# A change to a kernel

A Trainium2 kernel in raw Bass. Each change is traced through the code before it is run; then its result is given, and at the end why.

## The inputs

From the reference program:

~~~python
kernel_name = 'mk_seq_preln_d1_jaxref_r8_678c91'
~~~

The reference program's inputs, by name, type and shape:

~~~text
L0_attn_x: float32 [4, 512, 128]
L0_attn_wq: float32 [128, 128]
L0_attn_w_down: float32 [128, 64]
L0_attn_wk_up: float32 [64, 128]
L0_attn_wv_up: float32 [64, 128]
L0_attn_wo: float32 [128, 128]
L0_ffn_gate_w: float32 [8, 128]
L0_ffn_expert_bias: float32 [8]
L0_ffn_w1: float32 [8, 128, 352]
L0_ffn_w2: float32 [8, 352, 128]
L0_ffn_w3: float32 [8, 128, 352]
~~~

## The kernel

This version passes the check below. Parts that the changes do not touch are left out, as marked.

~~~python
from contextlib import ExitStack
import numpy as np
import concourse.bass as bass
from concourse import mybir
F32 = mybir.dt.float32
BF16 = mybir.dt.bfloat16
U32 = mybir.dt.uint32
I32 = mybir.dt.int32
ALU = mybir.AluOpType
ACT = mybir.ActivationFunctionType
AXX = mybir.AxisListType.X
P = 128
NB, T, E = 4, 512, 128
H = 16
# ... lines 15 to 18 left out
QT = T // P
NT = NB * QT
EPS = 1e-5
SCALE = 1.0 / float(np.sqrt(D))
# ... lines 23 to 25 left out
SHIFT_ROW = STEP * MASKS
ROWS = SHIFT_ROW + PARTS
BIG = 2.0 ** 126
HG = 4
NHG = H // HG
NU = NB * NHG
RING = 3
VR = 16
AUG = 32
NE, HID = 8, 352
# ... lines 36 to 44 stand in the diff
NM = len(UNITS)
def by_dimension(w):
    v = np.asarray(w).reshape(w.shape[0], H, D // 2, 2)
    own = v.transpose(0, 2, 3, 1).reshape(w.shape[0], E)
    swapped = v[..., ::-1].transpose(0, 2, 3, 1).reshape(w.shape[0], E)
    return np.stack([own, swapped], 1)
# ... lines 51 to 58 left out
def constants():
# ... lines 60 to 73 left out
    return {
        "c_rope": rope.reshape(P, 2 * T),
        "c_krows": np.tile(k_rows, (1, H)).astype(bf),
        "c_ones": np.ones((PARTS, H * T), np.float32).astype(bf),
        "c_qrows": np.tile(q_rows, (1, H)).astype(bf),
        "c_eye": np.eye(P, dtype=np.float32),
        "c_eye16": np.eye(P).astype(bf),
# ... lines 81 to 88 stand in the diff
    }
def build_block(nc, x, expert_bias, w1, w2, w3, out, l_wq, l_wkv, l_wo, l_gate,
                c_rope, c_krows, c_ones, c_qrows, c_eye, c_eye16, c_count, c_expert, c_table, c_dest, c_pad):
    ds = bass.ds
    with ExitStack() as ctx:
        def sb(name, shape, dt=F32):
            return ctx.enter_context(nc.sbuf_tensor(name, shape, dt))
        def ps(name, shape, dt=F32):
            return ctx.enter_context(nc.psum_tensor(name, shape, dt))
        def sem(name):
            return ctx.enter_context(nc.semaphore(name))
        q_dram = nc.dram_tensor("q_dram", (NB, PARTS, P, T), BF16, kind="Internal").ap()
        k_dram = nc.dram_tensor("k_dram", (NB, PARTS, P, T), BF16, kind="Internal").ap()
        rows_dram = nc.dram_tensor("rows_dram", ((NE + 1) * REGION, ROW), F32, kind="Internal").ap()
# ... lines 103 to 109 left out
        work = sb("work", [P, 8 * T])
# ... lines 111 to 114 left out
        attn = sb("attn", [P, QT, E])
# ... lines 116 to 121 left out
        eye = sb("eye", [P, P])
# ... lines 123 to 132 left out
        SR = PARTS * HG * QT
        shiftT = sb("shiftT", [SR, 2, P], BF16)
        inverse_sums = sb("inverse_sums", [P, QT, HG, 1])
        gwT = sb("gwT", [P, NE])
# ... lines 137 to 146 stand in the diff
        place = sb("place", [P, 2, QT], U32)
# ... lines 148 to 155 stand in the diff
        w13 = [place_of(w, 1)[:, 0:NE * HID].rearrange("p (e n) -> p e n", e=NE) for w in range(2)]
        w2_sb = place_of(0, 2)[:, 0:NE * 3 * E].rearrange("p (e j n) -> p e j n", e=NE, j=3)
        y_sb = place_of(0, 0).rearrange("p (k t e) -> p k t e", k=2, e=E)
        assert max(NE * HID, NE * 3 * E, 2 * NT * E) <= SEQ
        block_area, cut = place_of(1, 2), [0]
# ... lines 161 to 165 left out
        blk = of_block_area(4, ROW)
        blkT = of_block_area(2, P)
        gate = of_block_area(2, HID)
        hid = of_block_area(2, HID)
        hidT = of_block_area(2, HP)
        y_rows = of_block_area(4, E)
        where = of_block_area(4, 1).bitcast(U32)
        ps_a = ps("ps_a", [P, 2, T])
        ps_b = ps("ps_b", [P, 4, T])
        ps_o = ps("ps_o", [P, T])
# ... lines 176 to 185 left out
        half_set, rstd_done, xn_ready = sem("half_set"), sem("rstd_done"), sem("xn_ready")
        w_ready = sem("w_ready")
        xT_ps, xT_copied = sem("xT_ps"), sem("xT_copied")
        proj_done, rope_read = sem("proj_done"), sem("rope_read")
        q_step = sem("q_step")
        sum_done, part0_done, rest_done = sem("sum_done"), sem("part0_done"), sem("rest_done")
        part1_done, part2_done = sem("part1_done"), sem("part2_done")
        parts_saved = [[sem(f"q_saved{b}"), sem(f"k_saved{b}")] for b in range(NB)]
        group0_loaded = sem("group0_loaded")
        stack_loaded = [sem(f"stack_loaded{b}") for b in range(NB)]
        max_scores, max_read = sem("max_scores"), sem("max_read")
        shift_step = sem("shift_step")
        shift_loaded = [sem("shift_loaded0"), sem("shift_loaded1")]
        aug_filled = sem("aug_filled")
        scores_ready, exp_done, pv_done = sem("scores_ready"), sem("exp_done"), sem("pv_done")
        heads_copied, inv_done = sem("heads_copied"), sem("inv_done")
        bank_filled, bank_read = sem("bank_filled"), sem("bank_read")
        experts_loaded, pad_saved = sem("experts_loaded"), sem("pad_saved")
        stats2, moments2, var2, rstd2 = sem("stats2"), sem("moments2"), sem("var2"), sem("rstd2")
        xn2_ready, route_step, gate_exp = sem("xn2_ready"), sem("route_step"), sem("gate_exp")
# ... lines 206 to 211 stand in the diff
        up_done, gate_done, hid_done = sem("up_done"), sem("gate_done"), sem("hid_done")
        hidT_ps, hidT_copied, down_done, y_ready = sem("hidT_ps"), sem("hidT_copied"), sem("down_done"), sem("y_ready")
        y_sent = [sem(f"y_sent{k}") for k in range(4)]
        y_loaded = [sem(f"y_loaded{b}") for b in range(NB)]
        y_added, out_ready, out_saved = sem("y_added"), sem("out_ready"), sem("out_saved")
# ... lines 217 to 227 left out
        def _(sp):
            sp.dma_start(x_sb[:, tiles(0), :], x_tiles[:, tiles(0), :]).then_inc(x_loaded[0], 16)
            sp.dma_start(wkv, l_wkv).then_inc(wkv_loaded, 16)
            sp.dma_start(x_sb[:, tiles(1), :], x_tiles[:, tiles(1), :]).then_inc(x_loaded[1], 16)
# ... lines 232 to 270 left out
            for u in range(NU):
                load_shift(u)
                for c in range(2, 6):
                    b, w = chain_batch(c), c % 2
                    if u == SAVE_AFTER[c]:
                        for part in range(PARTS):
                            sp.wait_ge((part0_done, part1_done, part2_done)[part], c + 1)
                            save_part(b, w, part)
                    if u == LOAD_AFTER[c]:
                        if b >= RING:
                            sp.wait_ge(pv_done, QT * NHG * (b - RING + 1))
                        sp.wait_ge(parts_saved[b][w], 16 * PARTS)
                        load_stack(b, w, every, stack_loaded[b])
                if u == 0:
                    sp.dma_start(x_sb[:, tiles(3), :], x_tiles[:, tiles(3), :]).then_inc(x_loaded[3], 16)
                if u == 1:
                    mask_rows(2)
                    sp.dma_start(rows_dram[NE * REGION:NE * REGION + P, :], c_pad).then_inc(pad_saved, 16)
                if u == 2:
                    for dst, src in ((wo_sb[:], l_wo), (gwT[:], l_gate),
# ... lines 291 to 313 stand in the diff
                    sp.dma_start(y_sb[:, k, tiles(b), :], y_tok[k, :, tiles(b), :]).then_inc(y_loaded[b], 16)
            for b in range(NB):
                sp.wait_ge(out_ready, b + 1)
                sp.dma_start(out_tiles[:, tiles(b), :], x_sb[:, tiles(b), :]).then_inc(out_saved, 16)
            sp.wait_ge(out_saved, 16 * NB)
        @block.gpsimd
        def _(pool):
# ... lines 321 to 325 left out
            def normalise(b):
# ... lines 327 to 329 left out
                for j in range(QT):
                    t = b * QT + j
                    nc.gpsimd.tensor_scalar(xn[:, j], x_sb[:, t], moments[:, t, 0:1], rstd[:, t:t + 1],
                                            ALU.subtract, ALU.mult).then_inc(xn_ready, 1)
# ... lines 334 to 357 left out
            def second_deviation(b):
                pool.wait_ge(var2, b + 1)
                nc.gpsimd.tensor_tensor(rstd[:, 0:QT], veps[:, 0:QT], half[:], ALU.pow).then_inc(rstd2, 1)
            def second_norm(b):
                pool.wait_ge(rstd2, b + 1)
                if b:
                    pool.wait_ge(bank_filled, filled("turn", b - 1))
                    pool.wait_ge(rows_ready, 2 * QT * b)
                for j in range(QT):
                    nc.gpsimd.tensor_scalar(xn2[:, j], x_sb[:, b * QT + j, :], moments[:, j, 0:1], rstd[:, j:j + 1],
                                            ALU.subtract, ALU.mult).then_inc(xn2_ready, 1)
            def send_rows(b):
                pool.wait_ge(place_ready, b + 1)
                for j in range(QT):
                    for k in range(2):
                        pool.wait_ge(rows_ready, (b * QT + j) * 2 + k + 1)
                        nc.gpsimd.indirect_dma_start(
                            out=rows_dram, out_offset=bass.IndirectOffsetOnAxis(ap=place[:, k, j:j + 1], axis=0),
                            in_=rows[:, k, j, :], in_offset=None).then_inc(rows_sent, 16)
# ... lines 377 to 382 left out
            split(1)
            normalise(2)
            split(2)
            split(3)
# ... lines 387 to 398 stand in the diff
                nc.gpsimd.indirect_dma_start(
# ... lines 400 to 405 stand in the diff
            act.dma_start(w_proj[:, 0:2, :].rearrange("p i e -> p (i e)"), l_wq).then_inc(wq_loaded, 16)
            act.dma_start(rope[:].rearrange("p k t -> p (k t)"), c_rope).then_inc(rope_loaded, 16)
            act.dma_start(eye16[:], c_eye16).then_inc(eye16_loaded, 16)
            def copy_xT(b, bank):
# ... lines 410 to 415 left out
                nc.scalar.copy(xT[:, b % 2, :], bank).then_inc(xT_copied if b < 2 else bank_read, 1)
            def round_part0(c):
# ... lines 418 to 421 left out
                nc.scalar.copy(chain_parts(c)[:, 0], split_area[:, 2]).then_inc(part0_done, 1)
# ... lines 423 to 431 left out
            def exponential(p):
# ... lines 433 to 437 left out
                nc.scalar.activation(prob[:, v % 2, 2 * j:2 * j + 2, 0:n], ps_b2[:, j, :, 0:n], ACT.Exp,
                                     scale=SCALE).then_inc(exp_done, 1)
# ... lines 440 to 450 left out
            def scale_rows(b):
                act.wait_ge(xn2_ready, QT * (b + 1))
                act.wait_ge(route_step, STEPS_PER_ROUTE * b + STEPS_TO_SCORES)
                if b:
                    act.wait_ge(rows_sent, 16 * 2 * QT * b)
                for j in range(QT):
                    for k in range(2):
                        nc.scalar.activation(rows[:, k, j, 0:E], xn2[:, j], ACT.Copy,
                                             scale=picked[:, 0, k, j:j + 1]).then_inc(rows_ready, 1)
            def load_experts(b):
                act.wait_ge(pv_done, QT * NHG * (b + 1))
                if b == 1:
                    for w, src in enumerate((w1, w3)):
                        act.dma_start(w13[w], src.rearrange("e k n -> k e n")).then_inc(experts_loaded, 16)
                else:
                    for j, (j0, nj) in enumerate(HJ):
                        act.dma_start(w2_sb[0:nj, :, j, :], w2[:, j0:j0 + nj, :].rearrange("e k n -> k e n")).then_inc(experts_loaded, 16)
            copy_xT(0, ps_o[:])
            round_part0(0)
            copy_v(0)
            round_part1(0)
            copy_xT(1, ps_o[:])
# ... lines 473 to 479 stand in the diff
                    round_part0(n)
                elif what == "round1":
                    round_part1(n)
                elif what == "v":
                    copy_v(n)
                elif what == "scores":
# ... lines 486 to 488 left out
                elif what == "attn":
                    copy_bank("attn", n, attnT)
                elif what == "turn":
                    copy_bank("turn", n, xn2T)
                elif what == "gate exp":
                    exp_gate(n)
                elif what == "scale":
# ... lines 496 to 528 stand in the diff
                dve.wait_ge(x_loaded[b], 16)
                if b:
                    dve.wait_ge(moments_done, QT * b)
# ... lines 532 to 538 left out
                nc.vector.tensor_scalar(veps[:, tiles(b)], moments[:, tiles(b), 1], EPS, None, ALU.add).then_inc(var_done, 1)
            def norm(b):
# ... lines 541 to 543 left out
                for j in range(QT):
                    t = b * QT + j
                    nc.vector.tensor_scalar(xn[:, j], x_sb[:, t], moments[:, t, 0:1], rstd[:, t:t + 1],
                                            ALU.subtract, ALU.mult).then_inc(xn_ready, 1)
# ... lines 548 to 579 left out
            def split_maxima(u):
                own, done = negmax[:, u % 2], 4 * u
# ... lines 582 to 631 left out
            def second_norm(b):
                dve.wait_ge(rstd2, b + 1)
                dve.wait_ge(bank_filled, filled("turn", b - 1))
                dve.wait_ge(rows_ready, 2 * QT * b)
                for j in range(QT):
                    nc.vector.tensor_scalar(xn2[:, j], x_sb[:, b * QT + j, :], moments[:, j, 0:1], rstd[:, j:j + 1],
                                            ALU.subtract, ALU.mult).then_inc(xn2_ready, 1)
# ... lines 639 to 644 left out
            def choose(b):
# ... lines 646 to 667 left out
            def find_places(b):
# ... lines 669 to 673 left out
                nc.vector.tensor_tensor(expert[:, 1], expert[:, 1], added, ALU.add).then_inc(bank_read, 1)
# ... lines 675 to 678 left out
                dve.wait_ge(bank_read, filled("ranks", b))
            norm_stats(0)
            norm(0)
            dve.wait_ge(bank_filled, filled("wkv", 0))
            nc.vector.tensor_copy(w_proj[:, 2:5, :].rearrange("p i e -> p (i e)"), ps_m[:, 0:3 * E]).then_inc(bank_read, 1)
            norm_stats(1)
            dve.wait_ge(rope_loaded, 16)
            for b in range(2):
                if b == 1:
                    norm(1)
                    dve.wait_ge(sum_done, 1)
                for i in (2, 3):
                    rotate(b, i, split_area[:, i % 2])
# ... lines 692 to 698 stand in the diff
                    split_maxima(n)
                elif what == "shift":
                    copy_shiftT(n)
                elif what == "stats":
                    norm_stats(n)
                elif what == "project":
# ... lines 705 to 707 left out
                elif what == "out":
                    add_residual(n)
                elif what == "norm2" and n == NB - 1:
                    second_norm(n)
                elif what == "logits":
                    gate_input(n)
                elif what == "choose":
# ... lines 715 to 778 stand in the diff
                dve.wait_ge(y_added, b + 1)
                nc.vector.tensor_tensor(x_sb[:, tiles(b), :], x_sb[:, tiles(b), :], y_sb[:, 1, tiles(b), :], ALU.add).then_inc(out_ready, 1)
        @block.tensor
        def _(pe):
# ... lines 783 to 785 left out
            def turn_x(b):
# ... lines 787 to 794 left out
                for j in range(QT):
                    last = nc.tensor.transpose(bank[:, j * P:(j + 1) * P], xn[:, j, :], eye[:])
                last.then_inc(xT_ps if b < 2 else bank_filled, 1)
# ... lines 798 to 810 left out
            def project_v(b):
                take_bank("v", b)
                for j in range(QT):
                    last = nc.tensor.matmul(ps_m[:, j * P:(j + 1) * P], xT[:, b % 2, j * P:(j + 1) * P], w_proj[:, 4], start=True, stop=True)
# ... lines 815 to 819 left out
            def max_unit(m):
# ... lines 821 to 835 left out
                for a in range(nh):
                    h = HG * hg + a0 + a
                    last = nc.tensor.matmul(ps_a[:, m % 2, a * keys:(a + 1) * keys], qs(b, h, qt * P, P, SHIFT_ROW),
# ... lines 839 to 861 left out
            def values(v):
# ... lines 863 to 871 left out
                for a in range(HG):
                    c = (kt * H + HG * hg + a) * VR
                    last = nc.tensor.matmul(ps_o[a * AUG:(a + 1) * AUG, kt * P:T], v_aug[:, b % 2, c:c + AUG],
                                            prob[:, v % 2, a, 0:T - kt * P], start=kt == 0, stop=kt == QT - 1)
                last.then_inc(pv_done, 1)
            def turn_heads(u):
                pe.wait_ge(heads_copied, u + 1)
                take_bank("heads", u)
                for j in range(QT):
                    last = nc.tensor.transpose(ps_m[:, j * P:(j + 1) * P], heads_sb[:, u % 2, j * P:(j + 1) * P], eye[:])
                last.then_inc(bank_filled, 1)
            def turn_attn(b):
                take_bank("attn", b)
                for j in range(QT):
                    last = nc.tensor.transpose(ps_m[:, j * P:(j + 1) * P], attn[:, j, :], eye[:])
                last.then_inc(bank_filled, 1)
            def out_project(b):
# ... lines 889 to 891 left out
                for j in range(QT):
                    last = nc.tensor.matmul(ps_m[:, j * P:(j + 1) * P], attnT[:, j * P:(j + 1) * P], wo_sb[:], start=True, stop=True)
                last.then_inc(bank_filled, 1)
            def turn_xn2(b):
                pe.wait_ge(xn2_ready, QT * (b + 1))
                take_bank("turn", b)
                for j in range(QT):
                    last = nc.tensor.transpose(ps_m[:, j * P:(j + 1) * P], xn2[:, j, :], eye[:])
                last.then_inc(bank_filled, 1)
            def gate_logits(b):
                take_bank("logits", b)
                for j in range(QT):
                    last = nc.tensor.matmul(ps_m[:, j * NE:(j + 1) * NE], xn2T[:, j * P:(j + 1) * P], gwT[:], start=True, stop=True)
                last.then_inc(bank_filled, 1)
            def ranks(b):
# ... lines 907 to 913 left out
                for j in range(QT):
                    last = nc.tensor.matmul(ps_m[:, QT * NE:QT * NE + NE], count[:, 1], taken[:, j * NE:(j + 1) * NE],
                                            start=(j == 0), stop=(j == QT - 1))
                last.then_inc(bank_filled, 1)
            pe.wait_ge(wkv_loaded, 16)
            nc.tensor.matmul(ps_m[:, 0:3 * E], wkv[:, 0:E], wkv[:, E:4 * E], start=True, stop=True).then_inc(bank_filled, 1)
            pe.wait_ge(eye_loaded, 16)
            for b in range(2):
                turn_x(b)
# ... lines 923 to 929 stand in the diff
                    transpose_shift(n)
                elif what == "scores":
                    scores(n)
                elif what == "values":
                    values(n)
                elif what == "heads":
# ... lines 936 to 942 left out
                elif what == "attn":
                    turn_attn(n)
                elif what == "out":
                    out_project(n)
                elif what == "turn":
                    turn_xn2(n)
                elif what == "logits":
# ... lines 950 to 1001 stand in the diff
LOAD_AFTER = {2: 4, 3: 5, 4: 8, 5: 9}
def stages():
    at = [(4 * (u + 1), "shift", u) for u in range(NU)] + [(4 * (u + 3) + 2, "heads", u) for u in range(NU - 1)]
    at += [(2, "stats", 2), (12, "stats", 3)]
    for b, x, first, rounds, v in ((2, 5, (6, 7, 9, 10), (9, 11, 13, 15), 25), (3, 19, (20, 21, 23, 24), (23, 25, 27, 29), 41)):
        at += [(x, "x", b), (v, "v", b)] + [(g, "project", 4 * b + i) for i, g in enumerate(first)]
        c = 2 + 2 * (b - 2)
        at += [(rounds[0], "round0", c), (rounds[1], "round1", c), (rounds[2], "round0", c + 1), (rounds[3], "round1", c + 1)]
    chain = ("attn", "out", "norm2", "turn", "logits", "gate exp", "choose", "scale", "ranks")
# ... lines 1011 to 1021 stand in the diff
        left = MAX_PER_STEP[kt] if s < NU else 0
        v = g - 2 * QT
        def maximum(more):
            nonlocal m
            if more:
                order.append(("max", m))
                m += 1
        maximum(left)
        order += [(what, n) for when, what, n in at if when == g]
        for j in range(2):
            if v >= 0:
                order.append(("scores", 2 * v + j))
            maximum(left > 1 + j)
        if v >= 1:
            order.append(("values", v - 1))
            if v % QT == 0:
                order.append(("gather", v // QT - 1))
        maximum(left > 3)
# ... lines 1040 to 1050 stand in the diff
STACK_DMAS = 16 * (PARTS + PARTS * PARTS)
STEPS_PER_ROUTE, STEPS_TO_SCORES = 18, 12
_PLAIN = ["L0_attn_x", "L0_ffn_expert_bias", "L0_ffn_w1", "L0_ffn_w2", "L0_ffn_w3"]
_LAID_OUT = ["L0_attn_wq", "L0_attn_w_down", "L0_attn_wk_up", "L0_attn_wv_up", "L0_attn_wo", "L0_ffn_gate_w"]
def kernel(**inputs):
# ... lines 1056 to 1059 left out
    for name in _PLAIN:
        a = np.ascontiguousarray(inputs[name])
        arrays[name] = a
        args.append(nc.dram_tensor(name, a.shape, mybir.dt.from_np(a.dtype), kind="ExternalInput").ap())
# ... lines 1064 to 1072 left out
~~~

## The check

Each version is built for the chip and then run in the instruction-level simulator with its race detector on. The run must end, and the outputs must be finite and agree with the reference within bounds. A version can fail by a data race, a semaphore race, a deadlock, NaN or inf, wrong values, a read of memory that it has not written, or a refusal by the build. The simulator fills memory that was never written with NaN and refuses most reads of bytes that still belong to an earlier tile. The race detector takes semaphore waits and drains, with what follows from them, as order. Queue order serves between TensorE's matmuls and transposes, except in the row-tile case below; on another engine it does not order a compute instruction's write after an earlier compute instruction's read, whatever the distance. It also counts as data races, when nothing orders them, two engines on one PSUM bank and 32-partition quadrant, reads included; two matmuls from different row tiles of one tiling mode into one bank and quadrant; and two Pool instructions in which different Q7 cores both read or both write the same 16 partitions, the cores being counted from each operand's start partition. A wait on an engine's compute instruction covers its earlier compute instructions. Most reads of SBUF or PSUM bytes last written under another tensor's name are refused, padding included.

## Change 1, to the kernel above

~~~diff
--- before.py
+++ after.py
@@ -36,9 +36,10 @@
 HJ = [(0, 128), (128, 128), (256, 96)]
 HP = 3 * P
 REGION = NB * T + P
-NBLK = -(-(2 * NB * T + NE * (P - 1)) // P)
-NBLK += -NBLK % 4
-NQ = NBLK // 4
+EARLY = (2 * (NB - 1) * T - NE * (P - 1)) // P // 4 * 4
+NBLK = (2 * NB * T + NE * (P - 1)) // P
+LATE = NBLK - EARLY
+LATE_ROOM = LATE + -LATE % 4
 ROW = E + 1
 NOWHERE = 1 << 20
 UNITS = ([(3, a, 1) for a in range(HG)] + [(2, a, 1) for a in range(HG)] + [(1, a, 2) for a in range(0, HG, 2)] + [(0, 0, HG)])
@@ -81,8 +82,8 @@
         "c_count": np.stack([np.triu(np.ones((P, P)), 1), np.ones((P, P))], 1).astype(bf),
         "c_expert": np.tile(np.stack([np.arange(NE), REGION * np.arange(NE)]).astype(np.float32), (P, 1, 1)),
         "c_table": np.concatenate([
-            np.repeat(np.arange(NBLK), NE), np.tril(np.ones((NE, NE))).ravel(), REGION * np.arange(NE),
-            np.arange(NBLK), np.tile(8.0 ** np.arange(4), NQ)]).astype(np.float32)[None],
+            np.repeat(np.arange(LATE_ROOM), NE), np.tril(np.ones((NE, NE))).ravel(), REGION * np.arange(NE + 1),
+            P * np.arange(LATE_ROOM), np.tile(8.0 ** np.arange(4), LATE_ROOM // 4)]).astype(np.float32)[None],
         "c_dest": (np.arange(2)[None, None] * NB * T + np.arange(NT)[None, :, None] * P
                    + np.arange(P)[:, None, None]).astype(np.int32),
         "c_pad": pad,
@@ -137,10 +138,15 @@
         bias_sb = sb("bias_sb", [P, NE])
         expert = sb("expert", [P, 2, NE])
         dest = sb("dest", [P, NT, 2], I32)
-        table_in = sb("table_in", [1, NBLK * NE + NE * NE + NE + 2 * NBLK])
+        table_in = sb("table_in", [1, LATE_ROOM * NE + NE * NE + NE + 1 + 2 * LATE_ROOM])
         free_row = sb("free_row", [1, NE], I32)
-        first_rows = sb("first_rows", [1, NBLK], I32)
-        experts = sb("experts", [1, NQ], I32)
+        first_rows = sb("first_rows", [1, EARLY + LATE_ROOM], I32)
+        experts = sb("experts", [1, (EARLY + LATE_ROOM) // 4], I32)
+        early = sb("early", [1, NE + 1])
+        begin = sb("begin", [1, NE + 1])
+        step = sb("step", [1, NE])
+        wide = sb("wide", [1, 2, LATE_ROOM, NE])
+        narrow = sb("narrow", [1, 8, LATE_ROOM])
         route = sb("route", [P, 12, QT * NE])
         taken = sb("taken", [P, QT * NE], BF16)
         picked = sb("picked", [P, 4, 2, QT])
@@ -148,8 +154,6 @@
         prob = work[:, :].rearrange("p (s g t) -> p s g t", s=2, g=HG)
         q_area = work[:, 0:4 * T].rearrange("p (k t) -> p k t", k=4)
         wkv = work[0:L, 4 * T:4 * T + 4 * E]
-        tables = work[0:1, 0:2 * NBLK * NE].rearrange("p (k n) -> p k n", k=2)
-        short = work[0:1, 2 * NBLK * NE:(2 * NE + 8) * NBLK].rearrange("p (k n) -> p k n", k=8)
         SEQ = H * T // 2
         area = stack[:, :, :, :].rearrange("p w r n -> p (w r n)").bitcast(F32)
         place_of = lambda w, r: area[:, (w * RING + r) * SEQ:(w * RING + r + 1) * SEQ]
@@ -206,6 +210,7 @@
         taken_ready, rows_ready, place_ready = sem("taken_ready"), sem("rows_ready"), sem("place_ready")
         best_found = sem("best_found")
         rows_sent = sem("rows_sent")
+        early_step, early_ready = sem("early_step"), sem("early_ready")
         table_step, table_ready = sem("table_step"), sem("table_ready")
         blk_loaded = [sem(f"blk_loaded{k}") for k in range(4)]
         where_done, blkT_ps, blkT_copied = sem("where_done"), sem("blkT_ps"), sem("blkT_copied")
@@ -291,23 +296,33 @@
                                      (bias_sb[:], expert_bias.unsqueeze(0).to_broadcast([P, NE])),
                                      (count[:], c_count), (expert[:], c_expert), (table_in[:], c_table), (dest[:], c_dest)):
                         sp.dma_start(dst, src).then_inc(r_loaded, 16)
-            sp.wait_ge(table_ready, 1)
-            for e in range(0, NE, 2):
-                row = sp.value_load(free_row[0:1, e:e + 1], min_val=e * REGION, max_val=(e + 1) * REGION - P)
-                sp.dma_start(rows_dram[ds(row, P), :], c_pad).then_inc(pad_saved, 16)
+            def pad_even():
+                sp.wait_ge(table_ready, 1)
+                for e in range(0, NE, 2):
+                    row = sp.value_load(free_row[0:1, e:e + 1], min_val=e * REGION, max_val=(e + 1) * REGION - P)
+                    sp.dma_start(rows_dram[ds(row, P), :], c_pad).then_inc(pad_saved, 16)
             def load_block(n):
-                row = sp.value_load(first_rows[0:1, n:n + 1], min_val=0, max_val=NE * REGION)
-                sp.dma_start(blk[:, n % 4, :], rows_dram[ds(row, P), :]).then_inc(blk_loaded[n % 4], 16)
-            sp.wait_ge(table_ready, 2)
-            sp.wait_ge(rows_sent, 16 * 2 * NT)
-            sp.wait_ge(pad_saved, 16 * (NE + 1))
-            for n in range(NBLK):
+                if n == 0:
+                    sp.wait_ge(early_ready, 1)
+                    sp.wait_ge(rows_sent, 16 * 2 * QT * (NB - 1))
+                if n == EARLY:
+                    sp.wait_ge(table_ready, 2)
+                    sp.wait_ge(rows_sent, 16 * 2 * NT)
+                    sp.wait_ge(pad_saved, 16 * (NE + 1))
                 if n >= 4:
                     sp.wait_ge(blkT_ps, n - 3)
                     sp.wait_ge(where_done, n - 3)
+                row = sp.value_load(first_rows[0:1, n:n + 1], min_val=0, max_val=NE * REGION)
+                sp.dma_start(blk[:, n % 4, :], rows_dram[ds(row, P), :]).then_inc(blk_loaded[n % 4], 16)
+            for n in range(4):
                 load_block(n)
+            for what, n in LAST_STEPS:
+                if what == "turn blk" and n + 4 < NBLK:
+                    load_block(n + 4)
+                elif what == "pads":
+                    pad_even()
             for k in range(4):
-                sp.wait_ge(y_sent[k], 16 * (NBLK // 4))
+                sp.wait_ge(y_sent[k], 16 * len(range(k, NBLK, 4)))
             y_tok = y_dram.rearrange("(k t p) e -> k p t e", k=2, p=P)
             for b in range(NB):
                 for k in range(2):
@@ -387,12 +402,11 @@
             normalise(3)
             split(4)
             split(5)
-            for b in range(NB):
+            for b in range(NB - 1):
                 second_deviation(b)
-                if b < NB - 1:
-                    second_norm(b)
+                second_norm(b)
                 send_rows(b)
-            for n in range(NBLK):
+            def send_result(n):
                 k = n % 4
                 pool.wait_ge(where_done, n + 1)
                 pool.wait_ge(y_ready, n + 1)
@@ -400,6 +414,13 @@
                     out=y_dram, out_offset=bass.IndirectOffsetOnAxis(ap=where[:, k, :], axis=0),
                     in_=y_rows[:, k, :], in_offset=None, bounds_check=2 * NB * T - 1,
                     oob_is_err=False).then_inc(y_sent[k], 16)
+            for what, n in LAST_STEPS:
+                if what == "out":
+                    second_deviation(n)
+                elif what == "ranks":
+                    send_rows(n)
+                elif what == "down":
+                    send_result(n)
         @block.scalar
         def _(act):
             act.dma_start(eye[:], c_eye).then_inc(eye_loaded, 16)
@@ -473,7 +494,27 @@
             round_part0(1)
             copy_v(1)
             round_part1(1)
-            for what, n in STEPS:
+            def pad_odd():
+                act.wait_ge(table_ready, 1)
+                for e in range(1, NE, 2):
+                    row = act.value_load(free_row[0:1, e:e + 1], min_val=e * REGION, max_val=(e + 1) * REGION - P)
+                    act.dma_start(rows_dram[ds(row, P), :], c_pad).then_inc(pad_saved, 16)
+            def copy_blkT(n):
+                act.wait_ge(blkT_ps, n + 1)
+                if n >= 2:
+                    act.wait_ge(up_done, n - 1)
+                nc.scalar.copy(blkT[:, n % 2, :], ps_o[:, 0:P]).then_inc(blkT_copied, 1)
+            def silu(n):
+                act.wait_ge(up_done, n + 1)
+                if n >= 2:
+                    act.wait_ge(hid_done, n - 1)
+                nc.scalar.activation(gate[:, n % 2, :], ps_b[:, 2 * (n % 2), 0:HID], ACT.Silu).then_inc(gate_done, 1)
+            def copy_hidT(n):
+                act.wait_ge(hidT_ps, n + 1)
+                if n >= 2:
+                    act.wait_ge(down_done, n - 1)
+                nc.scalar.copy(hidT[:, n % 2, :], ps_a[:, n % 2, 0:HP]).then_inc(hidT_copied, 1)
+            for what, n in STEPS + LAST_STEPS:
                 if what == "x":
                     copy_xT(n, ps_m[:])
                 elif what == "round0":
@@ -496,33 +537,14 @@
                     scale_rows(n)
                 elif what == "experts":
                     load_experts(n)
-            act.wait_ge(table_ready, 1)
-            for e in range(1, NE, 2):
-                row = act.value_load(free_row[0:1, e:e + 1], min_val=e * REGION, max_val=(e + 1) * REGION - P)
-                act.dma_start(rows_dram[ds(row, P), :], c_pad).then_inc(pad_saved, 16)
-            def copy_blkT(n):
-                act.wait_ge(blkT_ps, n + 1)
-                if n >= 2:
-                    act.wait_ge(up_done, n - 1)
-                nc.scalar.copy(blkT[:, n % 2, :], ps_o[:, 0:P]).then_inc(blkT_copied, 1)
-            def silu(n):
-                act.wait_ge(up_done, n + 1)
-                if n >= 2:
-                    act.wait_ge(hid_done, n - 1)
-                nc.scalar.activation(gate[:, n % 2, :], ps_b[:, 2 * (n % 2), 0:HID], ACT.Silu).then_inc(gate_done, 1)
-            def copy_hidT(n):
-                act.wait_ge(hidT_ps, n + 1)
-                if n >= 2:
-                    act.wait_ge(down_done, n - 1)
-                nc.scalar.copy(hidT[:, n % 2, :], ps_a[:, n % 2, 0:HP]).then_inc(hidT_copied, 1)
-            copy_blkT(0)
-            for n in range(NBLK):
-                if n + 1 < NBLK:
-                    copy_blkT(n + 1)
-                silu(n)
-                if n:
-                    copy_hidT(n - 1)
-            copy_hidT(NBLK - 1)
+                elif what == "pads":
+                    pad_odd()
+                elif what == "turn blk":
+                    copy_blkT(n)
+                elif what == "up":
+                    silu(n)
+                elif what == "turn hid":
+                    copy_hidT(n)
         @block.vector
         def _(dve):
             def norm_stats(b):
@@ -692,7 +714,85 @@
                 for i in (0, 1):
                     rotate(b, i, q_area[:, i % 2])
                 split_queries(b)
-            for what, n in STEPS:
+            n0 = LATE_ROOM * NE
+            block_no = table_in[:, 0:n0].rearrange("p (n e) -> p n e", e=NE)
+            up_to = table_in[:, n0:n0 + NE * NE].rearrange("p (e f) -> p e f", e=NE)
+            n1 = n0 + NE * NE + NE + 1
+            region = table_in[:, n0 + NE * NE:n1]
+            block_row = table_in[:, n1:n1 + LATE_ROOM]
+            place_value = table_in[:, n1 + LATE_ROOM:n1 + 2 * LATE_ROOM]
+            S = [narrow[:, k] for k in range(8)]
+            e1 = lambda k: S[k][:, 0:NE]
+            n_early, n_table = [0], [0]
+            def early_tabled(instruction):
+                n_early[0] += 1
+                instruction.then_inc(early_step, 1)
+                dve.wait_ge(early_step, n_early[0])
+            def tabled(instruction):
+                n_table[0] += 1
+                instruction.then_inc(table_step, 1)
+                dve.wait_ge(table_step, n_table[0])
+            def early_table():
+                nb = EARLY
+                early_tabled(nc.vector.memset(early[:], 0.0))
+                early_tabled(nc.vector.tensor_tensor(e1(0).bitcast(I32), expert[0:1, 1], region[:, 0:NE], ALU.subtract))
+                early_tabled(nc.vector.tensor_scalar(e1(1).bitcast(I32), e1(0).bitcast(I32), P.bit_length() - 1, None, ALU.logical_shift_right))
+                early_tabled(nc.vector.tensor_copy(e1(2), e1(1).bitcast(I32)))
+                early_tabled(nc.vector.tensor_tensor(wide[:, 0, 0:NE], up_to, e1(2).unsqueeze(1).to_broadcast([1, NE, NE]), ALU.mult))
+                early_tabled(nc.vector.tensor_reduce(e1(3), wide[:, 0, 0:NE], AXX, ALU.add))
+                early_tabled(nc.vector.tensor_scalar(e1(4), e1(3), float(EARLY), None, ALU.min))
+                early_tabled(nc.vector.tensor_copy(early[:, 0:1], e1(4)[:, 0:1]))
+                early_tabled(nc.vector.tensor_tensor(early[:, 1:NE], e1(4)[:, 1:NE], e1(4)[:, 0:NE - 1], ALU.subtract))
+                early_tabled(nc.vector.tensor_scalar(e1(5), early[:, 0:NE], -float(P), float(REGION), ALU.mult, ALU.add))
+                early_tabled(nc.vector.tensor_tensor(wide[:, 0, 0:nb], block_no[:, 0:nb], e1(4).unsqueeze(1).to_broadcast([1, nb, NE]), ALU.is_ge))
+                early_tabled(nc.vector.tensor_tensor(wide[:, 1, 0:nb], wide[:, 0, 0:nb], e1(5).unsqueeze(1).to_broadcast([1, nb, NE]), ALU.mult))
+                early_tabled(nc.vector.tensor_reduce(S[6][:, 0:nb], wide[:, 1, 0:nb], AXX, ALU.add))
+                nc.vector.tensor_tensor(first_rows[:, 0:nb], S[6][:, 0:nb], block_row[:, 0:nb], ALU.add).then_inc(early_ready, 1)
+                early_tabled(nc.vector.tensor_reduce(S[7][:, 0:nb], wide[:, 0, 0:nb], AXX, ALU.add))
+                early_tabled(nc.vector.tensor_tensor(S[0][:, 0:nb], S[7][:, 0:nb], place_value[:, 0:nb], ALU.mult))
+                early_tabled(nc.vector.tensor_reduce(S[1][:, 0:nb // 4], S[0][:, 0:nb].rearrange("p (g n) -> p g n", n=4), AXX, ALU.add))
+                nc.vector.tensor_copy(experts[:, 0:nb // 4], S[1][:, 0:nb // 4]).then_inc(early_ready, 1)
+                early_tabled(nc.vector.tensor_scalar(begin[:], early[:], float(P), None, ALU.mult))
+                early_tabled(nc.vector.tensor_tensor(begin[:], begin[:], region, ALU.add))
+                early_tabled(nc.vector.tensor_tensor(step[:], begin[:, 1:NE + 1], begin[:, 0:NE], ALU.subtract))
+            def late_table():
+                nc.vector.tensor_copy(free_row[:], expert[0:1, 1]).then_inc(table_ready, 1)
+                tabled(nc.vector.tensor_tensor(e1(0), expert[0:1, 1], region[:, 0:NE], ALU.subtract))
+                tabled(nc.vector.tensor_scalar(e1(1).bitcast(I32), e1(0), float(P - 1), None, ALU.add))
+                tabled(nc.vector.tensor_scalar(e1(2).bitcast(I32), e1(1).bitcast(I32), P.bit_length() - 1, None, ALU.logical_shift_right))
+                tabled(nc.vector.tensor_copy(e1(3), e1(2).bitcast(I32)))
+                tabled(nc.vector.tensor_tensor(e1(4), e1(3), early[:, 0:NE], ALU.subtract))
+                tabled(nc.vector.tensor_tensor(wide[:, 0, 0:NE], up_to, e1(4).unsqueeze(1).to_broadcast([1, NE, NE]), ALU.mult))
+                tabled(nc.vector.tensor_reduce(e1(5), wide[:, 0, 0:NE], AXX, ALU.add))
+                tabled(nc.vector.tensor_scalar(e1(6), e1(4), -float(P), None, ALU.mult))
+                tabled(nc.vector.tensor_tensor(e1(7), e1(6), step[:], ALU.add))
+                tabled(nc.vector.tensor_tensor(wide[:, 0], block_no, e1(5).unsqueeze(1).to_broadcast([1, LATE_ROOM, NE]), ALU.is_ge))
+                tabled(nc.vector.tensor_tensor(wide[:, 1], wide[:, 0], e1(7).unsqueeze(1).to_broadcast([1, LATE_ROOM, NE]), ALU.mult))
+                tabled(nc.vector.tensor_reduce(S[0], wide[:, 1], AXX, ALU.add))
+                tabled(nc.vector.tensor_tensor(S[1], S[0], block_row, ALU.add))
+                nc.vector.tensor_scalar(first_rows[:, EARLY:], S[1], begin[:, 0:1], float(NE * REGION),
+                                        ALU.add, ALU.min).then_inc(table_ready, 1)
+                tabled(nc.vector.tensor_reduce(S[2], wide[:, 0], AXX, ALU.add))
+                tabled(nc.vector.tensor_scalar(S[3], S[2], float(NE - 1), None, ALU.min))
+                tabled(nc.vector.tensor_tensor(S[4], S[3], place_value, ALU.mult))
+                tabled(nc.vector.tensor_reduce(S[5][:, 0:LATE_ROOM // 4], S[4].rearrange("p (g n) -> p g n", n=4), AXX, ALU.add))
+                nc.vector.tensor_copy(experts[:, EARLY // 4:], S[5][:, 0:LATE_ROOM // 4]).then_inc(table_ready, 1)
+            def keep_where(n):
+                k = n % 4
+                dve.wait_ge(blk_loaded[k], n // 4 * 16 + 16)
+                if n >= 4:
+                    dve.wait_ge(y_sent[k], n // 4 * 16)
+                nc.vector.tensor_copy(where[:, k, :], blk[:, k, E:E + 1].bitcast(U32)).then_inc(where_done, 1)
+            def product(n):
+                dve.wait_ge(gate_done, n + 1)
+                if n >= 2:
+                    dve.wait_ge(hidT_ps, n - 1)
+                nc.vector.tensor_tensor(hid[:, n % 2, :], ps_b[:, 2 * (n % 2) + 1, 0:HID], gate[:, n % 2, :],
+                                        ALU.mult).then_inc(hid_done, 1)
+            def result(n):
+                dve.wait_ge(down_done, n + 1)
+                nc.vector.tensor_copy(y_rows[:, n % 4, :], ps_a[:, n % 2, HP:HP + E]).then_inc(y_ready, 1)
+            for what, n in STEPS + LAST_STEPS:
                 if what == "max":
                     maximum(n)
                 elif what == "split":
@@ -715,64 +815,15 @@
                     choose(n)
                 elif what == "ranks":
                     find_places(n)
-            n_table = [0]
-            def tabled(instruction):
-                n_table[0] += 1
-                instruction.then_inc(table_step, 1)
-                dve.wait_ge(table_step, n_table[0])
-            n0 = NBLK * NE
-            block_no = table_in[:, 0:n0].rearrange("p (n e) -> p n e", e=NE)
-            up_to = table_in[:, n0:n0 + NE * NE].rearrange("p (e f) -> p e f", e=NE)
-            first_row = table_in[:, n0 + NE * NE:n0 + NE * NE + NE]
-            n1 = n0 + NE * NE + NE
-            block_no1 = table_in[:, n1:n1 + NBLK]
-            place_value = table_in[:, n1 + NBLK:n1 + 2 * NBLK]
-            wide = [tables[:, k].rearrange("p (n e) -> p n e", e=NE) for k in range(2)]
-            S = [short[:, k] for k in range(8)]
-            e1 = lambda k: S[k][:, 0:NE]
-            nc.vector.tensor_copy(free_row[:], expert[0:1, 1]).then_inc(table_ready, 1)
-            tabled(nc.vector.tensor_tensor(e1(0), expert[0:1, 1], first_row, ALU.subtract))
-            tabled(nc.vector.tensor_scalar(e1(1).bitcast(I32), e1(0), float(P - 1), None, ALU.add))
-            tabled(nc.vector.tensor_scalar(e1(2).bitcast(I32), e1(1).bitcast(I32), P.bit_length() - 1, None, ALU.logical_shift_right))
-            tabled(nc.vector.tensor_copy(e1(3), e1(2).bitcast(I32)))
-            in_blocks = e1(3)
-            tabled(nc.vector.tensor_tensor(wide[0][:, 0:NE], up_to, in_blocks.unsqueeze(1).to_broadcast([1, NE, NE]), ALU.mult))
-            tabled(nc.vector.tensor_reduce(e1(4), wide[0][:, 0:NE], AXX, ALU.add))
-            tabled(nc.vector.tensor_tensor(wide[0], block_no, e1(4).unsqueeze(1).to_broadcast([1, NBLK, NE]), ALU.is_ge))
-            tabled(nc.vector.tensor_reduce(S[5], wide[0], AXX, ALU.add))
-            tabled(nc.vector.tensor_tensor(wide[1], wide[0], in_blocks.unsqueeze(1).to_broadcast([1, NBLK, NE]), ALU.mult))
-            tabled(nc.vector.tensor_reduce(S[6], wide[1], AXX, ALU.add))
-            tabled(nc.vector.tensor_tensor(S[7], block_no1, S[6], ALU.subtract))
-            tabled(nc.vector.tensor_scalar(S[0], S[5], float(NE), float(P), ALU.is_lt, ALU.mult))
-            tabled(nc.vector.tensor_tensor(S[1], S[7], S[0], ALU.mult))
-            tabled(nc.vector.tensor_scalar(S[2], S[5], float(REGION), None, ALU.mult))
-            nc.vector.tensor_tensor(first_rows[:], S[1], S[2], ALU.add).then_inc(table_ready, 1)
-            tabled(nc.vector.tensor_scalar(S[3], S[5], float(NE - 1), None, ALU.min))
-            tabled(nc.vector.tensor_tensor(S[4], S[3], place_value, ALU.mult))
-            tabled(nc.vector.tensor_reduce(S[6][:, 0:NQ], S[4].rearrange("p (g n) -> p g n", n=4), AXX, ALU.add))
-            nc.vector.tensor_copy(experts[:], S[6][:, 0:NQ]).then_inc(table_ready, 1)
-            def keep_where(n):
-                k = n % 4
-                dve.wait_ge(blk_loaded[k], n // 4 * 16 + 16)
-                if n >= 4:
-                    dve.wait_ge(y_sent[k], n // 4 * 16)
-                nc.vector.tensor_copy(where[:, k, :], blk[:, k, E:E + 1].bitcast(U32)).then_inc(where_done, 1)
-            def product(n):
-                dve.wait_ge(gate_done, n + 1)
-                if n >= 2:
-                    dve.wait_ge(hidT_ps, n - 1)
-                nc.vector.tensor_tensor(hid[:, n % 2, :], ps_b[:, 2 * (n % 2) + 1, 0:HID], gate[:, n % 2, :],
-                                        ALU.mult).then_inc(hid_done, 1)
-            def result(n):
-                dve.wait_ge(down_done, n + 1)
-                nc.vector.tensor_copy(y_rows[:, n % 4, :], ps_a[:, n % 2, HP:HP + E]).then_inc(y_ready, 1)
-            for n in range(NBLK):
-                keep_where(n)
-                product(n)
-                if n >= 2:
-                    result(n - 2)
-            result(NBLK - 2)
-            result(NBLK - 1)
+                elif what == "early table":
+                    early_table()
+                elif what == "late table":
+                    late_table()
+                elif what == "up":
+                    keep_where(n)
+                    product(n)
+                elif what == "down":
+                    result(n)
             for b in range(NB):
                 dve.wait_ge(y_loaded[b], 32)
                 nc.vector.tensor_tensor(x_sb[:, tiles(b), :], x_sb[:, tiles(b), :], y_sb[:, 0, tiles(b), :], ALU.add).then_inc(y_added, 1)
@@ -923,7 +974,50 @@
                 for i in (2, 3, 0, 1):
                     project(b, i)
                 project_v(b)
-            for what, n in STEPS:
+            def turn_blk(n):
+                if n == 0:
+                    pe.wait_ge(heads_copied, NU)
+                pe.wait_ge(blk_loaded[n % 4], 16 * (n // 4 + 1))
+                if n:
+                    pe.wait_ge(blkT_copied, n)
+                nc.tensor.transpose(ps_o[:, 0:P], blk[:, n % 4, 0:E], eye[:]).then_inc(blkT_ps, 1)
+            of = []
+            def experts_of(p):
+                if p == 0:
+                    pe.wait_ge(early_ready, 2)
+                if p == EARLY // 4:
+                    pe.wait_ge(table_ready, 3)
+                packed = pe.value_load(experts[0:1, p:p + 1], min_val=0, max_val=NE ** 4 - 1)
+                return [(packed >> 3 * i) & (NE - 1) for i in range(4)]
+            def up(n):
+                if n == 0:
+                    pe.wait_ge(experts_loaded, 16 * 5)
+                    pe.wait_ge(exp_done, 2 * QT * NU)
+                if n % 4 == 0:
+                    of.extend(experts_of(n // 4))
+                pe.wait_ge(blkT_copied, n + 1)
+                if n >= 2:
+                    pe.wait_ge(hid_done, n - 1)
+                for w in range(2):
+                    last = nc.tensor.matmul(ps_b[:, 2 * (n % 2) + w, 0:HID], blkT[:, n % 2, :], w13[w][:, ds(of[n], 1), :],
+                                            start=True, stop=True)
+                last.then_inc(up_done, 1)
+            def turn_hid(n):
+                if n == 0:
+                    pe.wait_ge(max_read, NM * NU)
+                pe.wait_ge(hid_done, n + 1)
+                if n >= 2:
+                    pe.wait_ge(y_ready, n - 1)
+                for j, (j0, nj) in enumerate(HJ):
+                    last = nc.tensor.transpose(ps_a[0:nj, n % 2, j * P:(j + 1) * P], hid[:, n % 2, j0:j0 + nj], eye[:])
+                last.then_inc(hidT_ps, 1)
+            def down(n):
+                pe.wait_ge(hidT_copied, n + 1)
+                for j, (j0, nj) in enumerate(HJ):
+                    last = nc.tensor.matmul(ps_a[:, n % 2, HP:HP + E], hidT[0:nj, n % 2, j * P:(j + 1) * P], w2_sb[0:nj, ds(of[n], 1), j, :],
+                                            start=(j == 0), stop=(j == 2))
+                last.then_inc(down_done, 1)
+            for what, n in STEPS + LAST_STEPS:
                 if what == "max":
                     max_unit(n)
                 elif what == "shift":
@@ -950,52 +1044,14 @@
                     gate_logits(n)
                 elif what == "ranks":
                     ranks(n)
-            def turn_blk(n):
-                pe.wait_ge(blk_loaded[n % 4], 16 * (n // 4 + 1))
-                if n:
-                    pe.wait_ge(blkT_copied, n)
-                nc.tensor.transpose(ps_o[:, 0:P], blk[:, n % 4, 0:E], eye[:]).then_inc(blkT_ps, 1)
-            def experts_of(p):
-                packed = pe.value_load(experts[0:1, p:p + 1], min_val=0, max_val=NE ** 4 - 1)
-                return [(packed >> 3 * i) & (NE - 1) for i in range(4)]
-            def up(n, e):
-                pe.wait_ge(blkT_copied, n + 1)
-                if n >= 2:
-                    pe.wait_ge(hid_done, n - 1)
-                for w in range(2):
-                    last = nc.tensor.matmul(ps_b[:, 2 * (n % 2) + w, 0:HID], blkT[:, n % 2, :], w13[w][:, ds(e, 1), :],
-                                            start=True, stop=True)
-                last.then_inc(up_done, 1)
-            def turn_hid(n):
-                pe.wait_ge(hid_done, n + 1)
-                if n >= 2:
-                    pe.wait_ge(y_ready, n - 1)
-                for j, (j0, nj) in enumerate(HJ):
-                    last = nc.tensor.transpose(ps_a[0:nj, n % 2, j * P:(j + 1) * P], hid[:, n % 2, j0:j0 + nj], eye[:])
-                last.then_inc(hidT_ps, 1)
-            def down(n, e):
-                pe.wait_ge(hidT_copied, n + 1)
-                for j, (j0, nj) in enumerate(HJ):
-                    last = nc.tensor.matmul(ps_a[:, n % 2, HP:HP + E], hidT[0:nj, n % 2, j * P:(j + 1) * P], w2_sb[0:nj, ds(e, 1), j, :],
-                                            start=(j == 0), stop=(j == 2))
-                last.then_inc(down_done, 1)
-            pe.wait_ge(experts_loaded, 16 * 5)
-            pe.wait_ge(table_ready, 3)
-            turn_blk(0)
-            of = []
-            for n in range(NBLK):
-                if n % 4 == 0:
-                    of += experts_of(n // 4)
-                if n + 1 < NBLK:
-                    turn_blk(n + 1)
-                up(n, of[n])
-                if n >= 1:
-                    turn_hid(n - 1)
-                if n >= 2:
-                    down(n - 2, of[n - 2])
-            turn_hid(NBLK - 1)
-            for n in (NBLK - 2, NBLK - 1):
-                down(n, of[n])
+                elif what == "turn blk":
+                    turn_blk(n)
+                elif what == "up":
+                    up(n)
+                elif what == "turn hid":
+                    turn_hid(n)
+                elif what == "down":
+                    down(n)
 MAX_PER_STEP = (4, 3, 2, 2)
 assert sum(MAX_PER_STEP) == NM
 SAVE_AFTER = {2: 2, 3: 3, 4: 6, 5: 7}
@@ -1011,11 +1067,10 @@
     for b, when in ((0, (27, 29, 31, 33, 35, 36, 37, 38, 39)), (1, (43, 45, 47, 49, 50, 51, 52, 53, 54)),
                     (2, (59, 60, 61, 63, 64, 65, 65, 66, 67))):
         at += [(g, what, b) for g, what in zip(when, chain)]
-    at += [(41, "experts", 1), (57, "experts", 2)]
-    last = [("heads", NU - 1)] + [(what, NB - 1) for what in chain]
-    return at, last
+    at += [(41, "experts", 1), (57, "experts", 2), (68, "early table", 0)]
+    return at
 def steps():
-    at, last = stages()
+    at = stages()
     order, m = [], 0
     for g in range(QT * (NU + 2)):
         s, kt = divmod(g, QT)
@@ -1040,11 +1095,30 @@
         if s < NU and kt == QT - 1:
             order.append(("split", s))
     order += [("values", QT * NU - 1), ("gather", NU - 1)]
-    return order + last
-STEPS = steps()
+    return order
+def last_steps():
+    order, done = [("heads", NU - 1), ("turn blk", 0)], 0
+    def blocks(k):
+        nonlocal done
+        for n in range(done, done + k):
+            if n + 1 < NBLK:
+                order.append(("turn blk", n + 1))
+            order.append(("up", n))
+            if n >= 1:
+                order.append(("turn hid", n - 1))
+            if n >= 2:
+                order.append(("down", n - 2))
+        done += k
+    for what, k in (("attn", 1), ("out", 1), ("norm2", 2), ("turn", 1), ("logits", 1), ("gate exp", 0), ("choose", 2),
+                    ("scale", 0), ("ranks", 1), ("late table", 0), ("pads", 1)):
+        blocks(k)
+        order.append((what, NB - 1))
+    blocks(NBLK - done)
+    return order + [("turn hid", NBLK - 1), ("down", NBLK - 2), ("down", NBLK - 1)]
+STEPS, LAST_STEPS = steps(), last_steps()
 BANK_STAGES = ("shift", "heads", "x", "project", "v", "attn", "out", "turn", "logits", "ranks")
 BANK_USE = {use: n for n, use in enumerate(
-    [("wkv", 0), ("v", 0), ("v", 1)] + [(what, n) for what, n in STEPS if what in BANK_STAGES])}
+    [("wkv", 0), ("v", 0), ("v", 1)] + [(what, n) for what, n in STEPS + LAST_STEPS if what in BANK_STAGES])}
 def chain_batch(c):
     return c if c < 2 else 2 + (c - 2) // 2
 R_LOADS = 16 * 7
~~~

### Trace

1. The hunks, in order.
- Constants: `EARLY`, `NBLK`, `LATE`, `LATE_ROOM` replace `NBLK`, `NQ`.
- `c_table` and `table_in` change layout. `first_rows` and `experts` are now sized from `EARLY + LATE_ROOM`. New SBUF tensors are `early`, `begin`, `step`, `wide`, `narrow`, and the aliases `tables` and `short` of `work` go.
- New semaphores are `early_step` and `early_ready`.
- SP: pads become `pad_even`, and loads gain two gates at n = 0 and n = `EARLY`.
- Pool, ACT, DVE and PE: batch 3's tail and the expert blocks are interleaved by `LAST_STEPS`, on ps_o, ps_b, ps_a and ps_m.
- `stages`, `steps`, `last_steps` and `BANK_USE` change.

2. Sizes. EARLY = (3072 - 1016)//128 = 16, already a multiple of 4. NBLK = 5112//128 = 39, LATE = 23, LATE_ROOM = 24. The old 40 was rounded up. Are 39 blocks enough? The sum of ceil(c/128) over 8 experts with total 4096 is at most floor((4096 + 8*127)/128) = 39. Are 16 full blocks certain after three batches? The sum of floor(c/128) is at least 2056/128, so at least 17. Both counts hold.

3. Table layout. `c_table` has 24*8 + 64 + 9 + 24 + 24 = 313 values, and `table_in` has 192 + 64 + 8 + 1 + 48 = 313. n1 = 192 + 64 + 9 = 265 matches the end of `region`. `first_rows` has 40 columns and `experts` has 10; the last use is n = 38, p = 9. Seven loads still match `R_LOADS`.

4. Early arithmetic. `expert[0:1, 1]` minus `region` gives counts, and the shift by 7 gives full blocks. `up_to` makes running sums, clipped to 16, and differences give `early`. The row of n in expert k is k*REGION - 128*sum(early below k) + 128n, which is that expert's next full block. For n = 15 the last sum is 16, so the expert number stays at most 7. `early[:, NE]` is zero from the memset, so `begin[8]` = 8*REGION.

5. Late arithmetic. Blocks are ceil(count/128) - early, never negative. Summing `step` - 128*late from `begin[0]` gives begin[k] - 128*(late blocks below k) + 128n. Beyond the total it is 8*REGION + 128*(n - total), and `ALU.min` sends it to the pad region, whose P rows exist. Expert numbers are clipped to 7. A partly full early block is left for the late part, since only floors are taken early. The tables give the right rows.

6. DVE hazards in the tables. Each `early_tabled` waits for itself. The two untracked writes read S[6] and S[1]; is either overwritten too soon? Later `early_tabled` waits cover them before `late_table` writes S[1] and S[6]. In the late part, S[1] is read by the untracked `first_rows` write and not rewritten. `wide` and `narrow` are written under their own names before reads. Early and late writes to `first_rows` use columns 0:16 and 16:40; `experts` uses 0:4 and 4:10, so SP and PE value loads of the early part touch other bytes. All operands are SBUF at partition 0, legal for VectorE.

7. Is `expert` ready at step 68? "ranks" for batch 2 stands at 67 and `find_places` ends with `dve.wait_ge(bank_read, filled("ranks", b))`. The update is visible.

8. Early loads. `sp.wait_ge(rows_sent, 16 * 2 * QT * (NB - 1))` is 384. Could batch 3's scatters fill this count while batch 2's are unfinished? The Trainium skill's DMA page warns of DMAs sharing one semaphore. But `scale_rows(3)` has `act.wait_ge(rows_sent, 16 * 2 * QT * b)`, also 384, before any batch 3 `rows_ready`, and `send_rows(3)` waits for `rows_ready`. So only 24 scatters can contribute, and 384 needs all of them. Closed.

9. DRAM overlap. Early blocks read full rows below each batch 2 count. Batch 3's scatters write at or above that count, and pads start at the final count. No byte is shared. Late loads at n = 16 wait for `rows_sent` 512, `pad_saved` 144 and `table_ready` 2; nine pads give 144.

10. Stack area. `blk` and its neighbours lie in `place_of(1, 2)`, batch 2's slot. Batch 3 is in slot 0. Can batch 2's K still be read? `rows_sent` 384 needs `find_places(2)`, which needs PE's `ranks(2)` at step 67; batch 2's last scores are v = 47 at g = 55, and PE completes matmuls in order. `w13` uses slot 1 and `w2_sb` uses (0, 2), both loaded earlier and gated by `experts_loaded` 80 = 16*5. `y_sb` in (0, 0) is loaded only after every `y_sent`.

11. PSUM now shared in time with batch 3's tail. The tail uses ps_m. `turn_blk(0)` writes ps_o after `heads_copied` 16. `up(0)` writes ps_b after `exp_done` 2*4*16 = 128, the two increments per v over 64 v. `turn_hid(0)` writes ps_a after `max_read` 11*16 = 176; its incrementing line is left out. Within blocks, n = 2: `up` waits `hid_done` 1, and `turn_hid` waits `y_ready` 1, so bank n % 2 has been read. The rows 96:128 of the third transposed piece hold finite earlier max scores, so the full copy reads written bytes.

12. Deadlock through orders. Does SP reach the pads before the load that waits for them? blocks before "pads" sum to 1+1+2+1+1+0+2+0+1+0+1 = 10, so "turn blk" has reached 10 and SP has issued load 14. Load 16 comes at "turn blk" 12, after "pads" on SP and ACT. PE's `table_ready` 3 wait is at `up(16)`, also later. `late_table` is after `up(8)` on DVE, needing only early blocks.

13. Pool order. Before "out", done = 2, with no "down", so `second_deviation(3)` is issued first; DVE's `second_norm(3)` follows two more blocks. `send_rows(3)` comes after down 6, whose y comes from DVE before `find_places(3)`. `keep_where(9)` waits `y_sent` for block 5, sent earlier. No cycle appears.

14. End counts. `y_sent` finals are 160, 160, 160, 144 for 10, 10, 10, 9 blocks. The last trip: blocks end at n = 38, then turn hid 38, down 37, down 38; loads stop at n + 4 < 39. `BANK_USE` keeps heads, attn, out, turn, logits, ranks in the old order. The ACT and DVE orders per block are the old ones.

15. SBUF growth: `wide` 1536, `narrow` 768, small rows about 100, less 636 from `table_in`, so about 1.8 KB; the total cannot be formed. Two semaphores are added.

16. Weighing. No fault is found. The riskiest new access is the early `rows_dram` load beside batch 3's scatter; it is held by the 384 wait, the gate in `scale_rows(3)` and disjoint rows. The forecast is a pass, with the remaining doubt on left-out lines such as `max_read`.

Verdict before the run: it passes the check (chance of passing: 82 in 100).

### Result

The version passed the check. It also gave the right result on a Trainium2 chip.

## Why change 1 passed

A near version deadlocked:

~~~text
DeadlockException: Deadlock detected!
simulate(): machine quiescent with 25 timeline(s) still parked — deadlock:
  core 0 I-1140: parked on SemWait { wait: SyncWait { sync_type: semaphore, id: 160, ant_name: Some("var2"), wait_mode: sem_ge_imm, wait_value: Some(4), wait_reg: None }, receive_overhead_ns: 35 }
  core 0 I-1845: parked on SemWait { wait: SyncWait { sync_type: semaphore, id: 179, ant_name: Some("blkT_ps"), wait_mode: sem_ge_imm, wait_value: Some(1), wait_reg: None }, receive_overhead_ns: 8 }
[cut]
~~~

From that version to this one:

~~~diff
--- before.py
+++ after.py
@@ -1068,5 +1068,5 @@
                     (2, (59, 60, 61, 63, 64, 65, 65, 66, 67))):
         at += [(g, what, b) for g, what in zip(when, chain)]
-    at += [(41, "experts", 1), (57, "experts", 2)]
+    at += [(41, "experts", 1), (57, "experts", 2), (68, "early table", 0)]
     return at
 def steps():
~~~

The easiest break is the new gate on SP. `load_block(0)` runs `sp.wait_ge(early_ready, 1)`, and only `early_table()` on VectorE raises `early_ready`. It is called only for an `"early table"` entry. The code's `(68, "early table", 0)` in `stages()` supplies it: `steps()` runs `g` up to 71, so 68 is emitted, after batch 2's `"ranks"` at 67 and before every entry of `LAST_STEPS`. The early table needs nothing from the blocks, so it cannot wait on them.

The near version lacks exactly that entry. SP then parks at `early_ready`, and block 0 is never loaded. TensorE stops in `turn_blk(0)` at `blk_loaded`, so the message's `blkT_ps` wait for 1 is likely ScalarE's `copy_blkT(0)`. VectorE likely stops in `keep_where(0)`, which precedes the batch 3 `"out"` entry, so the fourth `var2` increment never comes and Pool's `second_deviation(3)` parks at 4, as the message prints. The deciding rule is from the code: a wait needs an increment that some engine's list really issues ahead of the work depending on it. The message prints two of the 25 parked waits; the SP wait is not among the printed lines and follows from the code.

The trace in hindsight. The forecast was right. Steps 12 and 13 come nearest to deciding: ten blocks before `"pads"`, load 14 issued, load 16 at `"turn blk"` 12 all recount correctly. Neither names who raises `early_ready` nor checks that 68 lies within the 72 values of `g`; step 7 only assumes the early table at 68. That gap is the near version's fault. Steps 7 and 9 rest partly on left-out lines of `find_places`, and step 11 on the left-out `max_read` increment and on earlier contents of `ps_a`. The result settles the doubt over `max_read` and over space that steps 15 and 16 left open. The sums 313, 39, 384, 128 and 176 recount.

To carry over. When work moves into step lists shared by several engines and gains a new semaphore gate, find the list entry that issues its increment, check that the generating loop reaches it, and check that on the engine that raises it, it precedes that engine's first entry whose work depends on the gate.
